# A change to a kernel

A Trainium2 kernel in raw Bass for eight cores. Each change is traced through the code before it is run; then its result is given, and at the end why.

## The inputs

From the reference program:

~~~python
kernel_name = 'mk_adaln_d1_jaxref_1024_45a2c3'
~~~

The reference program's inputs, by name, type and shape, before any split over the cores:

~~~text
L0_attn_X: float32 [8, 2048, 1024]
L0_attn_Wq: float32 [1024, 1024]
L0_attn_Wk: float32 [1024, 1024]
L0_attn_Wv: float32 [1024, 1024]
L0_attn_W_G: float32 [1024, 1024]
L0_attn_W_O: float32 [1024, 1024]
L0_ffn_W1: float32 [1024, 4096]
L0_ffn_b1: float32 [4096]
L0_ffn_quantum_phases: float32 [4096]
L0_ffn_quantum_weights_real: float32 [4096]
L0_ffn_quantum_weights_imag: float32 [4096]
L0_ffn_W2: float32 [4096, 1024]
L0_ffn_b2: float32 [1024]
L0_c: float32 [8, 1024]
L0_wmod: float32 [1024, 6144]
~~~

## The kernel

This version passes the check below. Parts that the changes do not touch are left out, as marked.

~~~python
import numpy as np
import ml_dtypes
from contextlib import ExitStack
import concourse.bass as bass
import concourse.mybir as mybir
from concourse.bass_utils import run_bass_kernel_spmd
F32 = mybir.dt.float32
BF16 = mybir.dt.bfloat16
AF = mybir.ActivationFunctionType
ALU = mybir.AluOpType
AX = mybir.AxisListType
S, D, H, DH = 2048, 1024, 8, 128
DFF = 4096
NT = 4
NHEAD = NT * H
MAGIC = 12582912.0
PI_HI = float(np.float32(3.140625))
PI_LO = float(np.float32(np.pi - 3.140625))
GAMMAS = 1.0 - np.exp2(-5.0 - np.arange(8, dtype=np.float64))
GAMMA_C = [float(g ** 128) for g in GAMMAS]
def host_constants():
    cst = {}
    cst["id_bf"] = np.eye(128, dtype=np.float32).astype(ml_dtypes.bfloat16)
    n = np.arange(128, dtype=np.float64)
    keep = (n[None, :] >= n[:, None])
    cst["keep"] = keep.astype(np.float32)
    cst["cols"] = np.concatenate(
        [np.stack([GAMMAS[h] ** (-n) for h in range(8)], axis=1),
         np.full((128, 1), 1e-5),
         np.stack([1e-6 * 128.0 * GAMMAS[h] ** (-2.0 * n) for h in range(8)], axis=1)],
        axis=1).astype(np.float32)
    return cst
STREAM = [("ca", dk) for dk in range(8)] + [("sa", dk) for dk in range(8)]
N_EARLY = len(STREAM)
STREAM += [("x", 4 + i) for i in range(12)]
N_X = len(STREAM)
STREAM += [("x2", i) for i in range(16)]
ITEM = {key: i for i, key in enumerate(STREAM)}
MODSEG = {"sa": 0, "ca": 1, "ga": 2, "sb": 3, "cb": 4, "gb": 5}
COLUMN = {key: i for i, key in enumerate([(nm, k) for nm in ("ga", "sb", "cb", "gb") for k in range(8)])}
def stream_table():
    slot, nth, behind = [], [], {}
    count, last = [0] * 8, [None] * 8
    for i in range(len(STREAM)):
        s = i % 8 if i < N_EARLY else (i - N_EARLY) % 4 if i < N_X + 8 else (i - N_X) % 2
        slot.append(s)
        nth.append(count[s])
        if last[s] is not None:
            behind[i] = last[s]
        count[s] += 1
        last[s] = i
    return slot, nth, behind
def row_slot_table():
    place = {}
    for k in range(8):
        place[("ga", k)] = k
        place[("wo", k)] = k if k < 4 else k + 4
    for nm in ("sb", "cb"):
        for k in range(8):
            place[(nm, k)] = (0, 1, 8, 9)[k % 4]
    for k in range(8):
        place[("gb", k)] = (2, 3, 0, 1)[k % 4]
    table, count = {}, [0] * 12
    for key, slot in place.items():
        table[key] = (slot, count[slot])
        count[slot] += 1
    return table
WO_ORDER = (4, 5, 0, 1, 2, 3, 6, 7)
def vg_kind(t, j):
    first, second = ("g", "v") if t == 0 else ("v", "g")
    return (first if j < 8 else second), (j % 8) // 4, j % 4
HT_STEP = [[], [], [], [], [], [], [0, 1, 2], [3, 4, 5, 6, 7]]
MOD_STEP = [[], [], [0], [1], [2, 3], [4], [5, 6], [7]]
def bank_table():
    order = [("hT", 0, dk) for dk in range(8)] + [("vg", 0, j) for j in range(16)]
    first = len(order)
    for t in range(NT):
        for j in range(16 if t > 0 else 0):
            order.append(("vg", t, j))
        for s in range(8):
            n = 8 * t + s
            order.append(("q", n))
            order.append(("k", n))
            if t > 0:
                order.append(("wo", t - 1, s))
            if t == 0:
                order += [("hT", 1, dk) for dk in HT_STEP[s]]
    for fk in range(32):
        order.append(("w1", 0, fk))
        if 10 <= fk < 18:
            order.append(("wo", 3, fk - 10))
    wide = order.index(("wo", 3, 7)) + 1
    for t in range(NT):
        if t > 0:
            order += [("w1", t, fk) for fk in range(32)]
        if t == 0:
            order += [("w2", 0, m) for m in range(8)]
        else:
            for m in range(8):
                order.append(("w2", t, m))
    table, count = {}, [0] * 8
    for i, key in enumerate(order):
        b = i % 8 if i < first else (i - first) % 3 if i < wide else (i - wide + 3) % 8
        table[key] = (b, count[b])
        count[b] += 1
    return table, order
def build_program():
    nc = bass.Bass("TRN2", target_bir_lowering=False)
    X_h = nc.dram_tensor("L0_attn_X", [S, D], F32, kind="ExternalInput").ap()
    Wq_h = nc.dram_tensor("Wq_by_head", [D, D], F32, kind="ExternalInput").ap()
    Wk_h = nc.dram_tensor("Wk_by_head", [D, D], F32, kind="ExternalInput").ap()
    Wv_h = nc.dram_tensor("L0_attn_Wv", [D, D], F32, kind="ExternalInput").ap()
    Wg_h = nc.dram_tensor("L0_attn_W_G", [D, D], F32, kind="ExternalInput").ap()
    Wo_h = nc.dram_tensor("L0_attn_W_O", [D, D], F32, kind="ExternalInput").ap()
    W1_h = nc.dram_tensor("L0_ffn_W1", [D, DFF], F32, kind="ExternalInput").ap()
    W2_h = nc.dram_tensor("L0_ffn_W2", [DFF, D], F32, kind="ExternalInput").ap()
    vec_h = nc.dram_tensor("vecs", [128, 128], F32, kind="ExternalInput").ap()
    b2_h = nc.dram_tensor("L0_ffn_b2", [1, D], F32, kind="ExternalInput").ap()
    c_h = nc.dram_tensor("c_row", [1, D], F32, kind="ExternalInput").ap()
    wmT_h = nc.dram_tensor("wmod_T", [6 * D, D], F32, kind="ExternalInput").ap()
    cst_h = {}
    for name, arr in host_constants().items():
        dt = BF16 if arr.dtype == ml_dtypes.bfloat16 else F32
        cst_h[name] = nc.dram_tensor(name, list(arr.shape), dt, kind="ExternalInput").ap()
    x2_h = nc.dram_tensor("x2_scratch", [S, D], F32).ap()
    out_h = nc.dram_tensor("OUT", [S, D], F32, kind="ExternalOutput").ap()
    BASE = 16512
    def at(name, off, shape, dtype=F32):
        return nc.alloc_sbuf_tensor_at(name, shape, dtype, offset=BASE + off)
# ... lines 130 to 134 left out
    wo = at("wo", 65536, [128, 8, 1024], BF16)
# ... lines 136 to 143 left out
    A = 131072
# ... lines 145 to 162 left out
    slots += [at(f"slot{4 + i}", A + 8192 + 4096 * i, [128, 1024]) for i in range(4)]
    rows = [at("row0", 194560, [128, 1024]), at("row1", 202752, [128, 1024]),
            at("row2", 106496, [128, 1024]), at("row3", 110592, [128, 1024])]
    rows += [at(f"row{4 + i}", 65536 + 4096 * i, [128, 1024]) for i in range(4)]
    rows += [at(f"row{8 + i}", 172032 + 4096 * i, [128, 1024]) for i in range(2)]
    rows += [at(f"row{10 + i}", 163840 + 4096 * i, [128, 1024]) for i in range(2)]
    wvf = [at(f"wvf{k}", 65536 + 4096 * k if k < 4 else 98304 + 4096 * (k - 4), [128, 1024])
           for k in range(8)]
    diag = [at("diag0", 77824, [128, 8, 128]), at("diag1", 194560, [128, 8, 128])]
    xres = [at(f"xres{i}", 188416 + 2048 * i, [128, 512]) for i in range(3)]
    quant = at("quant", 188416, [128, 6, 96])
    gb = at("gb", 194560, [128, 1024])
    gbb2 = at("gbb2", 198656, [128, 1024])
    ga = at("ga", 198656, [128, 1024])
    u_b = [at(f"u{i}", 202752 + 1024 * i, [128, 512], BF16) for i in range(2)]
    t_b = [at(f"t{i}", 204800 + 2048 * i, [128, 512]) for i in range(2)]
    C = 208896
    id_bf = at("id_bf_sb", C, [128, 128], BF16)
    ones = at("ones_sb", C + 256, [128, 128])
# ... lines 182 to 203 left out
    gb_c = at("gb_c", C + 2496, [128, 8])
    sgn_c = at("sgn_c", C + 2528, [128, 8])
    dummy = at("dummy", C + 2560, [128, 2])
    b1_c = vecs[:, 0:32]
    hbuf = [hT0, hT1]
    def hT_of(tt):
        return hbuf[tt % 2] if tt < 4 else hT0
    slot_of, nth_of, behind = stream_table()
    row_of = row_slot_table()
    banks, order = bank_table()
    with ExitStack() as ctx:
        def sem(name):
            return ctx.enter_context(nc.semaphore(name))
        psum = [ctx.enter_context(nc.psum_tensor(f"pb{i}", [128, 512], F32)) for i in range(8)]
        s_vecs = sem("s_vecs_loaded")
        s_cols = sem("s_cols_loaded")
        s_keep = sem("s_keep_loaded")
        s_id = sem("s_identity_loaded")
        s_ones = sem("s_ones_written")
        s_b2 = sem("s_b2_loaded")
        s_crow = sem("s_c_row_loaded")
        s_crm = sem("s_c_row_spread_mm")
        s_maskg = sem("s_maskg_built")
        s_x0 = [sem(f"s_x0_{c}_loaded") for c in range(4)]
        s_x0v = sem("s_x0_var_ready")
        s_x0s = sem("s_x0_std_ready")
        s_x0n = sem("s_x0_normalised")
        s_h0 = sem("s_h0_modulated")
        s_ld = [sem(f"s_slot{i}_loaded") for i in range(8)]
        s_cons = sem("s_stream_item_used")
        s_ca1 = sem("s_first_scale_column_ready")
        s_hc = sem("s_h0_scaled")
        s_sab = sem("s_first_shift_spread")
        s_wvf = [sem(f"s_wvf{k}_loaded") for k in range(8)]
        s_vm = sem("s_wv_means_ready")
        s_wvl = sem("s_wv_left_half_centred_dve")
# ... lines 240 to 248 left out
        s_v = sem("s_dve_chain")
# ... lines 250 to 257 left out
        s_bcol = sem("s_second_mod_columns")
        s_wg = [sem(f"s_wg{k}_loaded") for k in range(8)]
        s_wqk = [sem(f"s_wqk_head{h}_loaded") for h in range(8)]
        s_w1 = [sem(f"s_w1q{q}_loaded") for q in range(4)]
        s_w2 = [sem(f"s_w2q{q}_loaded") for q in range(4)]
        s_sc = sem("s_scores_mm")
        s_ktp = sem("s_kT_mm")
        s_mask = sem("s_scores_masked")
        s_ktm = sem("s_kT_copied")
        s_kv = sem("s_kv_mm")
        s_m3 = sem("s_m123_ready")
        s_m4 = sem("s_m4_ready")
        s_mb = sem("s_mb_cast")
        s_mp = sem("s_mp_cast")
        s_av = sem("s_av_mm")
        s_gsq = sem("s_gn_squares")
        s_gstd = sem("s_gn_std")
        s_gated = sem("s_gated_ready")
        s_xl = [sem(f"s_xres{i}_loaded") for i in range(3)]
        s_st = [sem(f"s_xres{i}_stored") for i in range(3)]
        s_l2v = sem("s_ln2_var_ready")
        s_l2s = sem("s_ln2_std_ready")
        s_sin = sem("s_sin_ready")
        s_act = sem("s_act_ready")
        s_outr = sem("s_out_ready")
        s_tr = [sem(f"s_hpre{c}_transposed") for c in range(4)]
        s_gtr = [sem(f"s_gated{i}_transposed") for i in range(3)]
        s_h2 = sem("s_h_modulated_in_place")
        def wait_full(eng, key):
            b, u = banks[key]
            eng.wait_ge(s_full[b], u + 1)
        def wait_copied(eng, key):
            b, u = banks[key]
            eng.wait_ge(s_free[b], u + 1)
        def bank(key):
            return psum[banks[key][0]]
        def sem_full(key):
            return s_full[banks[key][0]]
        def sem_copied(key):
            return s_free[banks[key][0]]
        with nc.Block("blk") as blk:
            @blk.sync
            def _(sync):
                def issue(key):
                    kind, k = key
                    i = ITEM[key]
                    dst = slots[slot_of[i]]
                    if kind in MODSEG:
                        src = wmT_h[MODSEG[kind] * 1024 + k * 128:MODSEG[kind] * 1024 + (k + 1) * 128, :]
                    elif kind == "x":
                        src = X_h[k * 128:(k + 1) * 128, :]
                    else:
                        for e in (2 * k, 2 * k + 1):
                            sync.wait_ge(s_st[e % 3], 16 * (e // 3 + 1))
                        src = x2_h[k * 128:(k + 1) * 128, :]
                    if i in behind:
                        sync.wait_ge(s_cons, behind[i] + 1)
                    sync.dma_start(dst[:, :], src).then_inc(s_ld[slot_of[i]], 16)
                def res_load(n):
                    e = n % 32
                    rows, cs = slice((e // 2) * 128, (e // 2 + 1) * 128), slice((e % 2) * 512, (e % 2 + 1) * 512)
                    if n >= 32:
                        sync.wait_ge(s_st[e % 3], 16 * (e // 3 + 1))
                        src = x2_h[rows, cs]
                    else:
                        src = X_h[rows, cs]
                    sync.dma_start(xres[n % 3][:, :], src).then_inc(s_xl[n % 3], 16)
                def res_store(n):
                    e = n % 32
                    rows, cs = slice((e // 2) * 128, (e // 2 + 1) * 128), slice((e % 2) * 512, (e % 2 + 1) * 512)
                    if n < 32:
                        wait_copied(sync, ("wo", e // 8, e % 8))
                        dst = x2_h[rows, cs]
                    else:
                        sync.wait_ge(s_outr, e + 1)
                        dst = out_h[rows, cs]
                    sync.dma_start(dst, xres[n % 3][:, :]).then_inc(s_st[n % 3], 16)
                    if 3 <= n + 2 < 64:
                        sync.wait_ge(s_st[(n - 1) % 3], 16 * ((n - 1) // 3 + 1))
                        res_load(n + 2)
                def transposed(tt):
                    for c in range(4):
                        last = ("x", 4 * tt + c) if tt < 4 else ("x2", 4 * (tt - 4) + c)
                        sync.wait_ge(s_cons, ITEM[last] + 1)
                        sync.dma_start_transpose(hT_of(tt)[:, :, c * 128:(c + 1) * 128], hpre[:, c, :]
                                                 ).then_inc(s_tr[c], 16)
                def gated_transposed(n):
                    sync.wait_ge(s_gated, n + 1)
                    if n % 8 == 0 and n >= 16:
                        wait_full(sync, ("wo", n // 8 - 2, 7))
                    sync.dma_start_transpose(
                        gT[(n // 8) % 2][:, n % 8, :].rearrange("p (c d) -> p c d", c=4),
                        gated[n % 3][:, :, :].rearrange("p c d -> p (c d)")).then_inc(s_gtr[n % 3], 16)
                def first_x(c):
                    sync.dma_start(x0[c][:, :], X_h[c * 128:(c + 1) * 128, :]).then_inc(s_x0[c], 16)
                for c in range(4):
                    first_x(c)
                for dk in range(8):
                    issue(("ca", dk))
                for dk in range(8):
                    if dk < 4:
                        sync.wait_ge(s_wg[4 + dk], 16)
                    issue(("sa", dk))
                for k in range(8):
                    if k == 4:
                        sync.wait_ge(s_x0n, 4)
                    sync.dma_start(wvf[k][:, :], Wv_h[k * 128:(k + 1) * 128, :]).then_inc(s_wvf[k], 16)
                for c in range(4):
                    sync.wait_ge(s_wqk[c], 32)
                    issue(("x", 4 + c))
                sync.wait_ge(s_qdone, 1)
                for n in range(3):
                    res_load(n)
                for n in range(2):
                    gated_transposed(n)
                for c in range(4):
                    issue(("x", 8 + c))
                for n in range(2, 8):
                    gated_transposed(n)
                wait_full(sync, ("k", 7))
                sync.wait_ge(s_wod, 8)
                transposed(2)
                for g in range(8):
                    if g >= 2:
                        gated_transposed(6 + g)
                    res_store(g)
                    if g % 2 == 0:
                        issue(("x", 12 + g // 2))
                for n in (14, 15):
                    gated_transposed(n)
                wait_full(sync, ("k", 15))
                transposed(3)
                for g in range(8):
# ... lines 391 to 395 left out
                for n in (22, 23):
                    gated_transposed(n)
                wait_full(sync, ("k", 23))
                transposed(4)
                for g in range(8):
# ... lines 401 to 409 left out
                for t in range(NT):
                    if 1 <= t < 3:
                        for c in range(4):
                            issue(("x2", 4 * t + 4 + c))
                    for m in range(8):
                        if t < 3 and m == 0:
                            wait_full(sync, ("w1", t, 31))
                            transposed(5 + t)
                        res_store(32 + 8 * t + m)
                for i in range(3):
                    sync.wait_ge(s_st[i], 16 * len(range(i, 64, 3)))
            @blk.gpsimd
            def _(gpsimd):
                def head_weights(h):
                    for dst, src in ((wq, Wq_h), (wk, Wk_h)):
                        gpsimd.dma_start(dst[:, h, :, :], src[h * 128:(h + 1) * 128, :]
                                         ).then_inc(s_wqk[h], 16)
                def centre_right(k):
                    gpsimd.wait_ge(s_vm, k + 1)
                    gpsimd.tensor_tensor(wv[:, k, 512:1024].rearrange("p (h d) -> p h d", h=4),
                                         wvf[k][:, 512:1024].rearrange("p (h d) -> p h d", h=4),
                                         vmean[:, k, 4:8].unsqueeze(2).to_broadcast([128, 4, 128]),
                                         ALU.add).then_inc(s_wvp, 1)
                def row_load(nm, k):
                    slot, _ = row_of[(nm, k)]
                    if nm in MODSEG:
                        src = wmT_h[MODSEG[nm] * 1024 + k * 128:MODSEG[nm] * 1024 + (k + 1) * 128, :]
                    else:
                        src = Wo_h[k * 128:(k + 1) * 128, :]
                    gpsimd.dma_start(rows[slot][:, :], src).then_inc(s_lr[slot], 16)
                def summed(nm, k):
                    gpsimd.wait_ge(s_col, COLUMN[(nm, k)] + 1)
                def w1_block(q, dk):
                    gpsimd.dma_start(w1[q][:, dk, :],
                                     W1_h[dk * 128:(dk + 1) * 128, q * 1024:(q + 1) * 1024]
                                     ).then_inc(s_w1[q], 16)
                def w2_block(q, f):
                    fk = 8 * q + f
                    gpsimd.dma_start(w2[q][:, f, :], W2_h[fk * 128:(fk + 1) * 128, :]).then_inc(s_w2[q], 16)
# ... lines 449 to 480 left out
                def hpre_free(tt):
                    for c in range(4):
                        gpsimd.wait_ge(s_tr[c], 16 * (tt - 1))
# ... lines 484 to 489 left out
                for k in range(8):
# ... lines 491 to 493 left out
                    row_load("cb", k)
                wait_full(gpsimd, ("wo", 1, 7))
                for k in range(2):
                    row_load("gb", k)
                for k in range(2, 4):
                    summed("cb", k + 2)
                    row_load("gb", k)
                for k in range(4, 8):
                    summed("gb", k - 4)
                    row_load("gb", k)
                for dk in range(8):
                    wait_full(gpsimd, ("vg", 3, 7 + dk))
                    w1_block(0, dk)
                gpsimd.dma_start(gbb2[:, :], b2_h.to_broadcast([128, D])).then_inc(s_b2, 16)
                for h in range(8):
                    wait_full(gpsimd, ("q", 24 + h))
                    w1_block(1, h)
                    w1_block(2, h)
                for h in range(8):
                    wait_full(gpsimd, ("w1", 0, h) if h > 0 else ("k", 31))
                    w1_block(3, h)
                gpsimd.wait_ge(s_gated, 32)
                for f in range(8):
                    wait_full(gpsimd, ("w1", 0, f + 8))
                    w2_block(0, f)
                gpsimd.wait_ge(s_cons, ITEM[("x2", 7)] + 1)
                for f in range(8):
                    wait_full(gpsimd, ("w1", 0, f + 16))
                    w2_block(1, f)
                wait_full(gpsimd, ("wo", 3, 7))
                for f in range(8):
                    wait_full(gpsimd, ("w1", 0, f + 24))
                    w2_block(2, f)
                for f in range(8):
                    w2_block(3, f)
            @blk.tensor
            def _(tensor):
                pos = [0]
                def take(key):
                    assert order[pos[0]] == key, (order[pos[0]], key)
                    pos[0] += 1
                    b, u = banks[key]
                    if u > 0:
                        tensor.wait_ge(s_free[b], u)
                    return psum[b]
                def transposes_h(tt, dk):
                    p = take(("hT", tt, dk))
                    if dk == 0:
                        tensor.wait_ge(s_cons, ITEM[("x", 4 * tt + 3)] + 1)
                    for c in range(4):
                        mm = tensor.matmul(p[:, c * 128:(c + 1) * 128], hpre[:, c, dk * 128:(dk + 1) * 128],
                                           id_bf[:, :], start=True, stop=True)
                    mm.then_inc(sem_full(("hT", tt, dk)), 1)
                def first_transposes():
                    p = [take(("hT", 0, dk)) for dk in range(8)]
                    for c in range(4):
                        tensor.wait_ge(s_x0n, c + 1)
                        for dk in range(8):
                            mm = tensor.matmul(p[dk][:, c * 128:(c + 1) * 128],
                                               hpre[:, c, dk * 128:(dk + 1) * 128],
                                               id_bf[:, :], start=True, stop=True)
                            if c == 3:
                                mm.then_inc(sem_full(("hT", 0, dk)), 1)
# ... lines 557 to 596 left out
                def gate_rows(i):
                    t = 1 if i == 0 else 4
                    tensor.wait_ge(s_diag, i + 1)
                    tensor.wait_ge(s_mask, 8 * t)
                    tensor.wait_ge(s_ktm, 8 * t)
                    for half in range(2):
                        tensor.matmul(psum[3 + half][:, :], ones[:, :], diag[i][:, 4 * half:4 * half + 4, :],
                                      start=True, stop=True).then_inc(s_rowf, 1)
# ... lines 605 to 618 left out
                def proj(name, wt, n):
                    t, h = n // 8, n % 8
                    p = take((name, n))
                    if t == 0:
                        tensor.wait_ge(s_wqk[h], 32)
                    for dk in range(8):
                        mm = tensor.matmul(p[:, :], wt[:, h, dk, :], hT_of(t)[:, dk, :],
                                           start=(dk == 0), stop=(dk == 7))
                    mm.then_inc(sem_full((name, n)), 1)
# ... lines 628 to 681 left out
                def out_proj(t, g):
                    c, half = g // 2, g % 2
                    p = take(("wo", t, g))
                    if g == 0:
                        for i in range(3):
                            tensor.wait_ge(s_gtr[i], 16 * len(range(i, 8 * t + 8, 3)))
                        if t == 0:
                            tensor.wait_ge(s_wod, 8)
                    for h in range(8):
                        mm = tensor.matmul(p[:, :], gT[t % 2][:, h, c * 128:(c + 1) * 128],
                                           wo[:, h, half * 512:(half + 1) * 512],
                                           start=(h == 0), stop=(h == 7))
                    mm.then_inc(sem_full(("wo", t, g)), 1)
                def tail(t, j):
                    n0 = 8 * t
                    if j == 0:
                        skt(n0 + 7)
                    elif j == 1:
                        av(n0 + 6)
                        kv(n0 + 7)
                    elif j == 3:
                        av(n0 + 7)
                def w2_part(p, m, fks, first, last):
                    c, half = m // 2, m % 2
                    for fk in fks:
                        mm = tensor.matmul(p[:, :], act[:, fk, c * 128:(c + 1) * 128],
                                           w2[fk // 8][:, fk % 8, half * 512:(half + 1) * 512],
                                           start=(first and fk == fks[0]), stop=(last and fk == fks[-1]))
                    return mm
# ... lines 711 to 792 left out
            def _(scalar):
                def hT_copy(tt, dk):
                    key = ("hT", tt, dk)
                    wait_full(scalar, key)
                    scalar.activation(hT_of(tt)[:, dk, :], bank(key)[:, :], AF.Identity,
                                      bias=sa_c[:, dk:dk + 1], scale=ca_c[:, dk:dk + 1]
                                      ).then_inc(sem_copied(key), 1)
                def modulate(tt, dk):
                    sc, bi = (ca_c, sa_c) if tt < 4 else (cb_c, sb_c)
                    if dk == 0:
                        for c in range(4):
                            scalar.wait_ge(s_tr[c], 16 * (tt - 1))
                        if tt == 4:
                            scalar.wait_ge(s_bcol, 1)
                    scalar.activation(hT_of(tt)[:, dk, :], hT_of(tt)[:, dk, :], AF.Identity,
                                      bias=bi[:, dk:dk + 1], scale=sc[:, dk:dk + 1]).then_inc(s_h2, 1)
                def first_scale(dk):
                    scalar.wait_ge(s_ca1, dk + 1)
                    wait_copied(scalar, ("hT", 0, dk))
                    scalar.activation(hT1[:, dk, :], hT0[:, dk, :], AF.Copy, scale=ca_c[:, dk:dk + 1]
                                      ).then_inc(s_hc, 1)
                def first_modulate(dk):
                    scalar.wait_ge(s_cons, ITEM[("sa", dk)] + 1)
                    scalar.wait_ge(s_hc, dk + 1)
                    scalar.activation(hT0[:, dk, :], hT0[:, dk, :], AF.Identity,
                                      bias=sa_c[:, dk:dk + 1], scale=ca_c[:, dk:dk + 1]).then_inc(s_h0, 1)
                def centre_left(k):
                    scalar.wait_ge(s_vm, k + 1)
                    for h in range(4):
                        op = scalar.activation(wv[:, k, h * 128:(h + 1) * 128], wvf[k][:, h * 128:(h + 1) * 128],
                                               AF.Identity, bias=vmean[:, k, h:h + 1])
                    op.then_inc(s_wva, 1)
                def gate_copy(i, dst):
                    for half in range(2):
                        scalar.wait_ge(s_rowf, 2 * i + half + 1)
                        scalar.activation(dst[:, half * 512:(half + 1) * 512], psum[3 + half][:, :], AF.Copy
                                          ).then_inc(s_rowc, 1)
                def vg_copy(t, j):
                    w, half, c = vg_kind(t, j)
                    key = ("vg", t, j)
                    if t > 0 and j == 8:
                        scalar.wait_ge(s_gated, 8 * t)
                    wait_full(scalar, key)
                    dst = v_sb if w == "v" else g_sb
                    scalar.activation(dst[:, c, half * 512:(half + 1) * 512], bank(key)[:, :],
                                      AF.Copy if w == "v" else AF.Silu).then_inc(sem_copied(key), 1)
                def k_copy(n):
                    key = ("k", n)
                    wait_full(scalar, key)
                    scalar.activation(kring[n % 2][:, :, :], bank(key)[:, :], AF.Copy
                                      ).then_inc(sem_copied(key), 1)
                def ktm_copy(n):
                    scalar.wait_ge(s_ktp, n + 1)
                    scalar.activation(ktm[n % 2][:, :, :], psum[4][:, :], AF.Copy,
                                      scale=cols[:, n % 8:n % 8 + 1]).then_inc(s_ktm, 1)
                def squares(n):
                    p = psum[6 + n % 2]
                    scalar.wait_ge(s_av, n + 1)
                    for c in range(4):
                        op = scalar.activation(junk[:, c, :], p[:, c * 128:(c + 1) * 128], AF.Square,
                                               accum_out=ss[:, n % 2, c:c + 1])
                    op.then_inc(s_gsq, 1)
                    scalar.wait_ge(s_gsq, n + 1)
                    scalar.activation(gstd[:, n % 2, :], ss[:, n % 2, :], AF.Sqrt,
                                      bias=cols[:, 9 + n % 8:10 + n % 8], scale=1.0 / 128.0
                                      ).then_inc(s_gstd, 1)
                def m4_cast(n):
                    h = n % 8
                    scalar.wait_ge(s_m4, n + 1)
                    scalar.activation(mp[:, h, :], mst[:, h, :], AF.Copy, scale=GAMMA_C[h]
                                      ).then_inc(s_mp, 1)
                def m_cast(n):
                    scalar.wait_ge(s_m3, n + 1)
                    scalar.activation(mb[:, :, :], chain[n % 2][:, :, :], AF.Copy,
                                      scale=GAMMA_C[n % 8]).then_inc(s_mb, 1)
                def ln_std(b):
                    scalar.wait_ge(s_lnv, b)
                    scalar.activation(stdA[:, :], mvA[:, :, 1], AF.Sqrt, bias=cols[:, 8:9]
                                      ).then_inc(s_lns, 1)
                def ln2_std(t):
                    scalar.wait_ge(s_l2v, 4 * (t + 1))
                    scalar.activation(std2[:, 4 * t:4 * t + 4], mv2[:, 4 * t:4 * t + 4, 1], AF.Sqrt,
                                      bias=cols[:, 8:9]).then_inc(s_l2s, 1)
# ... lines 876 to 889 left out
                def tail_behind(t, j):
                    if j == 1:
                        m_cast(8 * t + 7)
# ... lines 893 to 978 left out
            def _(vector):
                chained = [0]
                def after(inst):
                    chained[0] += 1
                    inst.then_inc(s_v, 1)
                    vector.wait_ge(s_v, chained[0])
                def loaded(key):
                    i = ITEM[key]
                    vector.wait_ge(s_ld[slot_of[i]], 16 * (nth_of[i] + 1))
                    return slots[slot_of[i]]
                def quantum_args():
                    x, k, r = [quant[:, i, :] for i in (0, 1, 2)]
                    th, b1 = vecs[:, 32:64], vecs[:, 0:32]
                    vector.tensor_copy(x[:, 0:32], th)
                    vector.tensor_scalar(x[:, 32:64], th, float(np.pi / 2), None, ALU.add)
                    after(vector.scalar_tensor_tensor(x[:, 64:96], b1, 0.1, th, ALU.mult, ALU.add))
                    after(vector.tensor_scalar(k, x, float(1.0 / np.pi), MAGIC, ALU.mult, ALU.add))
                    after(vector.tensor_scalar(k, k, MAGIC, None, ALU.subtract))
                    after(vector.scalar_tensor_tensor(r, k, -PI_HI, x, ALU.mult, ALU.add))
                    after(vector.scalar_tensor_tensor(r, k, -PI_LO, r, ALU.mult, ALU.add))
                    vector.sem_inc(s_qarg, 1)
                def quantum_signs():
                    k, r, p, sg = [quant[:, i, :] for i in (1, 2, 3, 5)]
                    after(vector.tensor_scalar(p, k, 0.5, MAGIC, ALU.mult, ALU.add))
                    after(vector.tensor_scalar(p, p, MAGIC, None, ALU.subtract))
                    after(vector.scalar_tensor_tensor(p, p, -2.0, k, ALU.mult, ALU.add))
                    after(vector.scalar_tensor_tensor(p, p, -2.0, p, ALU.mult, ALU.mult))
                    after(vector.tensor_scalar(sg, p, 1.0, None, ALU.add))
                    vector.tensor_copy(be_c[:, :], r[:, 64:96])
                def quantum_amplitude():
                    sc, sg = quant[:, 4, :], quant[:, 5, :]
                    wr, wi = vecs[:, 64:96], vecs[:, 96:128]
                    vector.wait_ge(s_qsin, 1)
                    after(vector.tensor_mul(sc[:, 0:64], sc[:, 0:64], sg[:, 0:64]))
                    vector.tensor_mul(sc[:, 0:32], sc[:, 0:32], wi)
                    after(vector.tensor_mul(sc[:, 32:64], sc[:, 32:64], wr))
                    after(vector.tensor_add(sc[:, 0:32], sc[:, 0:32], sc[:, 32:64]))
                    after(vector.scalar_tensor_tensor(sc[:, 0:32], sc[:, 0:32], 0.1, wi, ALU.mult, ALU.mult))
                    after(vector.tensor_mul(ap_c[:, :], sc[:, 0:32], sg[:, 64:96]))
                    vector.sem_inc(s_qdone, 1)
                def ln_stats(srcs, part=range(4)):
                    for c in part:
                        x = srcs(c)
                        vector.bn_stats(st6[:, c, 0, :], x[:, 0:512])
                        op = vector.bn_stats(st6[:, c, 1, :], x[:, 512:1024])
                    if 3 not in part:
                        return
                    after(op)
                    for c in range(4):
                        op = vector.bn_aggr(mvA[:, c, :], st6[:, c, :, :])
                    op.then_inc(s_lnv, 1)
                def ln_normalise(b, srcs, used, part=range(4)):
                    if 0 in part:
                        vector.wait_ge(s_lns, b)
                        after(vector.reciprocal(rstdA[:, :], stdA[:, :]))
                        if b <= 2:
                            wait_full(vector, ("hT", b - 1, 7))
                    for c in part:
                        if b == 3:
                            vector.wait_ge(s_tr[c], 16)
                        vector.tensor_scalar(hpre[:, c, :], srcs(c)[:, :], mvA[:, c, 0:1], rstdA[:, c:c + 1],
                                             ALU.subtract, ALU.mult).then_inc(used, 1)
                def ln2_reciprocal(t):
                    vector.wait_ge(s_l2s, t + 1)
                    after(vector.reciprocal(rstd2[:, 4 * t:4 * t + 4], std2[:, 4 * t:4 * t + 4]))
                def ln2_normalise(t, c):
                    i = 4 * t + c
                    vector.wait_ge(s_tr[c], 16 * (t + 2))
                    x = loaded(("x2", i))
                    vector.tensor_scalar(hpre[:, c, :], x[:, :], mv2[:, i, 0:1], rstd2[:, i:i + 1],
                                         ALU.subtract, ALU.mult).then_inc(s_cons, 1)
                def first_stats(c):
                    vector.wait_ge(s_x0[c], 16)
                    vector.bn_stats(st6[:, c, 0, :], x0[c][:, 0:512])
                    after(vector.bn_stats(st6[:, c, 1, :], x0[c][:, 512:1024]))
                    after(vector.bn_aggr(mvA[:, c, :], st6[:, c, :, :]))
                    vector.sem_inc(s_x0v, 1)
                def first_normalise(c):
                    vector.wait_ge(s_x0s, c + 1)
                    after(vector.reciprocal(rstdA[:, c:c + 1], stdA[:, c:c + 1]))
                    vector.tensor_scalar(hpre[:, c, :], x0[c][:, :], mvA[:, c, 0:1], rstdA[:, c:c + 1],
                                         ALU.subtract, ALU.mult).then_inc(s_x0n, 1)
                def first_column(name, dk, dst):
                    x = loaded((name, dk))
                    vector.scalar_tensor_tensor(x[:, :], x[:, :], 1.0, silu_r[:, :], ALU.mult, ALU.mult,
                                                accum_out=dst[:, dk:dk + 1]).then_inc(s_cons, 1)
                    vector.wait_ge(s_cons, ITEM[(name, dk)] + 1)
                def scale_column(dk):
                    first_column("ca", dk, ca_c)
                    vector.tensor_scalar(ca_c[:, dk:dk + 1], ca_c[:, dk:dk + 1], 1.0, None, ALU.add
                                         ).then_inc(s_ca1, 1)
                def shift_column(dk):
                    first_column("sa", dk, sa_c)
                    vector.tensor_copy(sa_b[:, dk, :], sa_c[:, dk:dk + 1].to_broadcast([128, 128])
                                       ).then_inc(s_sab, 1)
                def row_loaded(nm, k):
                    slot, nth = row_of[(nm, k)]
                    vector.wait_ge(s_lr[slot], 16 * (nth + 1))
                    return rows[slot]
                def mod_column(nm, k, dst):
                    x = row_loaded(nm, k)
                    vector.scalar_tensor_tensor(x[:, :], x[:, :], 1.0, silu_r[:, :], ALU.mult, ALU.mult,
                                                accum_out=dst[:, k:k + 1]).then_inc(s_col, 1)
                def clamp_column(nm, col, dg):
                    vector.wait_ge(s_col, COLUMN[(nm, 7)] + 1)
                    after(vector.tensor_scalar(sgn_c[:, :], col[:, :], 0.0, 0.5, ALU.is_ge, ALU.subtract))
                    after(vector.scalar_tensor_tensor(col[:, :], col[:, :], 2.0, sgn_c[:, :], ALU.mult, ALU.mult))
                    after(vector.tensor_scalar(col[:, :], col[:, :], 0.25, 2.0, ALU.max, ALU.mult))
                    after(vector.tensor_mul(col[:, :], sgn_c[:, :], col[:, :]))
                    vector.tensor_mul(dg[:, :, :], id_bf[:, :].unsqueeze(1).to_broadcast([128, 8, 128]),
                                      col[:, :].unsqueeze(2).to_broadcast([128, 8, 128])).then_inc(s_diag, 1)
                def wo_scale(k):
                    x = row_loaded("wo", k)
                    vector.tensor_mul(wo[:, k, :], x[:, :], ga[:, :]).then_inc(s_wod, 1)
                def wv_means(k):
                    mean = vmean[:, k, :]
                    vector.wait_ge(s_wvf[k], 16)
                    after(vector.tensor_reduce(mean, wvf[k][:, :].rearrange("p (h d) -> p h d", h=8),
                                               AX.X, ALU.add))
                    vector.tensor_scalar(mean, mean, -1.0 / 128.0, None, ALU.mult).then_inc(s_vm, 1)
                def centre_left(k):
                    vector.wait_ge(s_vm, k + 1)
                    vector.tensor_add(wv[:, k, 0:512].rearrange("p (h d) -> p h d", h=4),
                                      wvf[k][:, 0:512].rearrange("p (h d) -> p h d", h=4),
                                      vmean[:, k, 0:4].unsqueeze(2).to_broadcast([128, 4, 128])
                                      ).then_inc(s_wvl, 1)
                def first_v_copy(j):
                    key = ("vg", 0, j)
                    _, half, c = vg_kind(0, j)
                    wait_full(vector, key)
                    vector.tensor_copy(v_sb[:, c, half * 512:(half + 1) * 512], bank(key)[:, :]
                                       ).then_inc(sem_copied(key), 1)
                def second_modulate(dk):
                    key = ("hT", 1, dk)
                    wait_full(vector, key)
                    vector.tensor_scalar(hT1[:, dk, :], bank(key)[:, :], ca_c[:, dk:dk + 1], sa_c[:, dk:dk + 1],
                                         ALU.mult, ALU.add).then_inc(sem_copied(key), 1)
                def q_copy(n):
                    key = ("q", n)
                    wait_full(vector, key)
                    vector.tensor_copy(qring[n % 3][:, :, :],
                                       bank(key)[:, :].rearrange("p (c d) -> p c d", c=4)
                                       ).then_inc(sem_copied(key), 1)
                def mask(n):
                    h = n % 8
                    vector.wait_ge(s_sc, n + 1)
                    vector.tensor_mul(abuf[n % 2][:, :, :],
                                      psum[3][:, :].rearrange("p (c d) -> p c d", c=4),
                                      maskg[:, h, :].unsqueeze(1).to_broadcast([128, 4, 128])
                                      ).then_inc(s_mask, 1)
                def states(n):
# ... lines 1130 to 1136 left out
                    for c in range(4 if t < 3 else 3):
                        dst = ch[:, c, :] if c < 3 else mst[:, h, :]
                        kv = psum[5][:, c * 128:(c + 1) * 128]
                        if t == 0 and c == 0:
                            op = vector.tensor_copy(dst, kv)
                        else:
                            src = mst[:, h, :] if c == 0 else ch[:, c - 1, :]
                            op = vector.scalar_tensor_tensor(dst, src, GAMMA_C[h], kv, ALU.mult, ALU.add)
                        if c < 2:
                            after(op)
                        elif c == 2:
                            op.then_inc(s_m3, 1)
                            if t < 3:
# ... lines 1150 to 1158 left out
                    for c in range(4):
                        op = vector.scalar_tensor_tensor(gated[n % 3][:, c, :],
                                                         psum[6 + n % 2][:, c * 128:(c + 1) * 128],
                                                         grs[:, n % 2, c:c + 1],
                                                         g_sb[:, c, h * 128:(h + 1) * 128],
                                                         ALU.mult, ALU.mult)
                    op.then_inc(s_gated, 1)
                def residual(t, g):
                    key, n = ("wo", t, g), 8 * t + g
                    xr = xres[n % 3]
                    wait_full(vector, key)
                    vector.wait_ge(s_xl[n % 3], 16 * (n // 3 + 1))
                    vector.tensor_add(xr[:, :], bank(key)[:, :], xr[:, :]).then_inc(sem_copied(key), 1)
                    wait_copied(vector, key)
                    op = vector.bn_stats(st6w[:, g % 2, :], xr[:, :])
                    if g % 2 == 1:
                        after(op)
                        vector.bn_aggr(mv2[:, 4 * t + g // 2, :], st6w[:, :, :]).then_inc(s_l2v, 1)
                def tail(t, j):
                    n0 = 8 * t
                    if j == 0:
                        mask(n0 + 7)
                        if t >= 1:
                            ln2_reciprocal(t - 1)
                    elif j == 1:
                        states(n0 + 7)
                        gate(n0 + 6)
                    elif j == 3:
                        gate(n0 + 7)
                def from_stream(t):
                    return lambda c: loaded(("x", 4 * t + c))
                def in_slots(t):
                    return lambda c: slots[slot_of[ITEM[("x", 4 * t + c)]]]
                first_stats(0)
                for c in range(1, 4):
# ... lines 1194 to 1215 left out
                for t in range(NT):
# ... lines 1217 to 1248 left out
                    for s in range(8):
# ... lines 1250 to 1268 left out
                        if t == 2 and s % 2 == 1:
                            mod_column("cb", s // 2, cb_c)
                        if t == 3 and s in (1, 3):
                            mod_column("gb", 6 + s // 2, gb_c)
                for t in range(NT):
                    if t == 2:
                        ln2_reciprocal(3)
                    for fk in range(32):
                        key, n = ("w1", t, fk), 32 * t + fk
                        if t == 0:
                            tail(3, fk)
                        tb = t_b[n % 2]
                        if n >= 2:
                            vector.wait_ge(s_act, n - 1)
                        vector.wait_ge(s_sin, n + 1)
                        vector.scalar_tensor_tensor(tb[:, :], u_b[n % 2][:, :], ap_c[:, fk:fk + 1],
                                                    bank(key)[:, :], ALU.mult, ALU.add
                                                    ).then_inc(sem_copied(key), 1)
                        wait_copied(vector, key)
                        vector.tensor_scalar(act[:, fk, :], tb[:, :], b1_c[:, fk:fk + 1], 0.0,
                                             ALU.add, ALU.max).then_inc(s_act, 1)
                        if t == 0 and 10 <= fk < 18:
                            residual(3, fk - 10)
                        if t == 0 and fk == 4:
                            clamp_column("gb", gb_c, diag[1])
                        if t == 0 and 5 <= fk < 9:
                            ln2_normalise(1, fk - 5)
                        if t == 0 and fk == 20:
                            vector.wait_ge(s_b2, 16)
                            vector.wait_ge(s_rowc, 4)
                            vector.tensor_mul(gbb2[:, :], gbb2[:, :], gb[:, :]).then_inc(s_gbb2, 1)
                        if 1 <= t < 3 and fk in (20, 22, 24, 26):
                            ln2_normalise(t + 1, (fk - 20) // 2)
                    for m in range(8):
                        key, e = ("w2", t, m), 8 * t + m
                        n, cs = 32 + e, slice((m % 2) * 512, (m % 2 + 1) * 512)
                        tb, xr = t_b[m % 2], xres[n % 3]
                        if e == 0:
                            vector.wait_ge(s_gbb2, 1)
                        vector.wait_ge(s_xl[n % 3], 16 * (n // 3 + 1))
                        after(vector.tensor_add(xr[:, :], xr[:, :], gbb2[:, cs]))
                        wait_full(vector, key)
                        vector.tensor_mul(tb[:, :], bank(key)[:, :], gb[:, cs]).then_inc(sem_copied(key), 1)
                        wait_copied(vector, key)
                        vector.tensor_add(xr[:, :], xr[:, :], tb[:, :]).then_inc(s_outr, 1)
    return nc
_CACHED = {}
def kernel(**inputs):
    nc = _CACHED.get("nc")
# ... lines 1318 to 1321 left out
    def f32(k):
        return np.ascontiguousarray(np.asarray(inputs[k]))
    def columns(a, n):
        return np.asarray(a).reshape(n, 128).T
    X, Cc = f32("L0_attn_X"), f32("L0_c")
    base = {}
# ... lines 1328 to 1349 left out
~~~

## The check

Each version is built for the chip and then run in the instruction-level simulator with its race detector on. The run must end, and the outputs must be finite and agree with the reference within bounds. A version can fail by a data race, a semaphore race, a deadlock, NaN or inf, wrong values, a read of memory that it has not written, or a refusal by the build. The simulator fills memory that was never written with NaN and refuses most reads of bytes that still belong to an earlier tile. The race detector takes semaphore waits and drains, with what follows from them, as order. Queue order serves between TensorE's matmuls and transposes, except in the row-tile case below; on another engine it does not order a compute instruction's write after an earlier compute instruction's read, whatever the distance. It also counts as data races, when nothing orders them, two engines on one PSUM bank and 32-partition quadrant, reads included; two matmuls from different row tiles of one tiling mode into one bank and quadrant; and two Pool instructions in which different Q7 cores both read or both write the same 16 partitions, the cores being counted from each operand's start partition. A wait on an engine's compute instruction covers its earlier compute instructions. Most reads of SBUF or PSUM bytes last written under another tensor's name are refused, padding included.

## Change 1, to the kernel above

~~~diff
--- before.py
+++ after.py
@@ -65,6 +65,9 @@
         table[key] = (slot, count[slot])
         count[slot] += 1
     return table
+def xres_table():
+    place = [n % 5 if n < 32 else (n - 32) % 3 for n in range(64)]
+    return place, [place[:n].count(place[n]) for n in range(64)]
 WO_ORDER = (4, 5, 0, 1, 2, 3, 6, 7)
 def vg_kind(t, j):
     first, second = ("g", "v") if t == 0 else ("v", "g")
@@ -169,7 +172,7 @@
     wvf = [at(f"wvf{k}", 65536 + 4096 * k if k < 4 else 98304 + 4096 * (k - 4), [128, 1024])
            for k in range(8)]
     diag = [at("diag0", 77824, [128, 8, 128]), at("diag1", 194560, [128, 8, 128])]
-    xres = [at(f"xres{i}", 188416 + 2048 * i, [128, 512]) for i in range(3)]
+    xres = [at(f"xres{i}", 188416 + 2048 * i if i < 3 else 192512 + 2048 * i, [128, 512]) for i in range(5)]
     quant = at("quant", 188416, [128, 6, 96])
     gb = at("gb", 194560, [128, 1024])
     gbb2 = at("gbb2", 198656, [128, 1024])
@@ -210,6 +213,7 @@
         return hbuf[tt % 2] if tt < 4 else hT0
     slot_of, nth_of, behind = stream_table()
     row_of = row_slot_table()
+    xr_of, xr_nth = xres_table()
     banks, order = bank_table()
     with ExitStack() as ctx:
         def sem(name):
@@ -273,8 +277,8 @@
         s_gsq = sem("s_gn_squares")
         s_gstd = sem("s_gn_std")
         s_gated = sem("s_gated_ready")
-        s_xl = [sem(f"s_xres{i}_loaded") for i in range(3)]
-        s_st = [sem(f"s_xres{i}_stored") for i in range(3)]
+        s_xl = [sem(f"s_xres{i}_loaded") for i in range(5)]
+        s_st = [sem(f"s_xres{i}_stored") for i in range(5)]
         s_l2v = sem("s_ln2_var_ready")
         s_l2s = sem("s_ln2_std_ready")
         s_sin = sem("s_sin_ready")
@@ -298,6 +302,8 @@
         with nc.Block("blk") as blk:
             @blk.sync
             def _(sync):
+                def stored(n):
+                    sync.wait_ge(s_st[xr_of[n]], 16 * (xr_nth[n] + 1))
                 def issue(key):
                     kind, k = key
                     i = ITEM[key]
@@ -308,7 +314,7 @@
                         src = X_h[k * 128:(k + 1) * 128, :]
                     else:
                         for e in (2 * k, 2 * k + 1):
-                            sync.wait_ge(s_st[e % 3], 16 * (e // 3 + 1))
+                            stored(e)
                         src = x2_h[k * 128:(k + 1) * 128, :]
                     if i in behind:
                         sync.wait_ge(s_cons, behind[i] + 1)
@@ -317,11 +323,11 @@
                     e = n % 32
                     rows, cs = slice((e // 2) * 128, (e // 2 + 1) * 128), slice((e % 2) * 512, (e % 2 + 1) * 512)
                     if n >= 32:
-                        sync.wait_ge(s_st[e % 3], 16 * (e // 3 + 1))
+                        stored(e)
                         src = x2_h[rows, cs]
                     else:
                         src = X_h[rows, cs]
-                    sync.dma_start(xres[n % 3][:, :], src).then_inc(s_xl[n % 3], 16)
+                    sync.dma_start(xres[xr_of[n]][:, :], src).then_inc(s_xl[xr_of[n]], 16)
                 def res_store(n):
                     e = n % 32
                     rows, cs = slice((e // 2) * 128, (e // 2 + 1) * 128), slice((e % 2) * 512, (e % 2 + 1) * 512)
@@ -331,9 +337,17 @@
                     else:
                         sync.wait_ge(s_outr, e + 1)
                         dst = out_h[rows, cs]
-                    sync.dma_start(dst, xres[n % 3][:, :]).then_inc(s_st[n % 3], 16)
-                    if 3 <= n + 2 < 64:
-                        sync.wait_ge(s_st[(n - 1) % 3], 16 * ((n - 1) // 3 + 1))
+                    sync.dma_start(dst, xres[xr_of[n]][:, :]).then_inc(s_st[xr_of[n]], 16)
+                    if 5 <= n + 3 < 32:
+                        stored(n - 2)
+                        res_load(n + 3)
+                    elif n == 31:
+                        for m in (30, 31, 27):
+                            stored(m)
+                        for m in range(32, 35):
+                            res_load(m)
+                    elif 35 <= n + 2 < 64:
+                        stored(n - 1)
                         res_load(n + 2)
                 def transposed(tt):
                     for c in range(4):
@@ -376,6 +390,8 @@
                     gated_transposed(n)
                 wait_full(sync, ("k", 7))
                 sync.wait_ge(s_wod, 8)
+                for n in (3, 4):
+                    res_load(n)
                 transposed(2)
                 for g in range(8):
                     if g >= 2:
@@ -416,8 +432,8 @@
                             wait_full(sync, ("w1", t, 31))
                             transposed(5 + t)
                         res_store(32 + 8 * t + m)
-                for i in range(3):
-                    sync.wait_ge(s_st[i], 16 * len(range(i, 64, 3)))
+                for n in range(61, 64):
+                    stored(n)
             @blk.gpsimd
             def _(gpsimd):
                 def head_weights(h):
@@ -504,7 +520,6 @@
                 for dk in range(8):
                     wait_full(gpsimd, ("vg", 3, 7 + dk))
                     w1_block(0, dk)
-                gpsimd.dma_start(gbb2[:, :], b2_h.to_broadcast([128, D])).then_inc(s_b2, 16)
                 for h in range(8):
                     wait_full(gpsimd, ("q", 24 + h))
                     w1_block(1, h)
@@ -516,6 +531,9 @@
                 for f in range(8):
                     wait_full(gpsimd, ("w1", 0, f + 8))
                     w2_block(0, f)
+                for n in (28, 29):
+                    gpsimd.wait_ge(s_st[xr_of[n]], 16 * (xr_nth[n] + 1))
+                gpsimd.dma_start(gbb2[:, :], b2_h.to_broadcast([128, D])).then_inc(s_b2, 16)
                 gpsimd.wait_ge(s_cons, ITEM[("x2", 7)] + 1)
                 for f in range(8):
                     wait_full(gpsimd, ("w1", 0, f + 16))
@@ -1165,9 +1183,9 @@
                     op.then_inc(s_gated, 1)
                 def residual(t, g):
                     key, n = ("wo", t, g), 8 * t + g
-                    xr = xres[n % 3]
+                    xr = xres[xr_of[n]]
                     wait_full(vector, key)
-                    vector.wait_ge(s_xl[n % 3], 16 * (n // 3 + 1))
+                    vector.wait_ge(s_xl[xr_of[n]], 16 * (xr_nth[n] + 1))
                     vector.tensor_add(xr[:, :], bank(key)[:, :], xr[:, :]).then_inc(sem_copied(key), 1)
                     wait_copied(vector, key)
                     op = vector.bn_stats(st6w[:, g % 2, :], xr[:, :])
@@ -1293,7 +1311,7 @@
                             clamp_column("gb", gb_c, diag[1])
                         if t == 0 and 5 <= fk < 9:
                             ln2_normalise(1, fk - 5)
-                        if t == 0 and fk == 20:
+                        if t == 0 and fk == 27:
                             vector.wait_ge(s_b2, 16)
                             vector.wait_ge(s_rowc, 4)
                             vector.tensor_mul(gbb2[:, :], gbb2[:, :], gb[:, :]).then_inc(s_gbb2, 1)
@@ -1302,10 +1320,10 @@
                     for m in range(8):
                         key, e = ("w2", t, m), 8 * t + m
                         n, cs = 32 + e, slice((m % 2) * 512, (m % 2 + 1) * 512)
-                        tb, xr = t_b[m % 2], xres[n % 3]
+                        tb, xr = t_b[m % 2], xres[xr_of[n]]
                         if e == 0:
                             vector.wait_ge(s_gbb2, 1)
-                        vector.wait_ge(s_xl[n % 3], 16 * (n // 3 + 1))
+                        vector.wait_ge(s_xl[xr_of[n]], 16 * (xr_nth[n] + 1))
                         after(vector.tensor_add(xr[:, :], xr[:, :], gbb2[:, cs]))
                         wait_full(vector, key)
                         vector.tensor_mul(tb[:, :], bank(key)[:, :], gb[:, cs]).then_inc(sem_copied(key), 1)
~~~

### Trace

1. Hunks in order.
- `xres_table` places tile n in slot n % 5 for n < 32 and in slot (n - 32) % 3 after that, with a per-slot use count.
- `xres` grows to five tiles. Slots 0..2 are unchanged; slots 3 and 4 sit at 198656 and 200704.
- `s_xl` and `s_st` grow to five semaphores each, and `stored(n)` waits for the store of tile n.
- `issue`, `res_load` and `res_store` use the table. The lookahead is three tiles for n < 29, there is a block at n == 31, and then two tiles.
- Sync loads tiles 3 and 4 after `s_wod` reaches 8. The closing waits become tiles 61..63.
- GpSimd moves the `gbb2` load behind `w2_block(0, f)` and behind the stores of tiles 28 and 29.
- Vector: `residual` and the w2 loop use the table, and the `gbb2` multiply moves from fk 20 to fk 27.

2. Space. Each tile is 512 * 4 = 2048 bytes. Slot 3 is 192512 + 6144 = 198656..200704 and slot 4 is 200704..202752. Together they cover exactly `ga` and `gbb2` (both 198656..202752). `gb` and `diag1` end at 198656, and `row1` and `u0` start at 202752. So the new overlaps among the printed names are with `ga` and `gbb2` only.

3. Do the loads of tiles 3 and 4 meet a live `ga`? `ga` is read by `wo_scale`, whose multiply carries `.then_inc(s_wod, 1)`. Sync runs `sync.wait_ge(s_wod, 8)` just before `for n in (3, 4): res_load(n)`. All eight reads are therefore complete, and so is the `gate_copy` write that they consumed. Closed by that wait.

4. Table by hand. Tiles 0..4 go to slots 0..4. At n = 2 the store is followed by `stored(0)` and `res_load(5)` into slot 0. At n = 15: `stored(13)`, then tile 18 into slot 3, and 13 % 5 = 3. At n = 28: `stored(26)`, then tile 31 into slot 1. n = 29 and n = 30 load nothing. n = 31 loads tiles 32, 33 and 34 into slots 0, 1 and 2. n = 32 gives 34, below 35, so nothing. n = 33 waits for tile 32 and loads tile 35 into slot 0. n = 61 loads tile 63. Every tile is loaded once.

5. Semaphore counts. Slot 0 holds tiles 0, 5, ..., 30 (seven uses), so tile 32 is its use 7 and `residual` or the w2 loop waits for 16 * 8. Slot 2 holds 2, 7, ..., 27 (six), so tile 34 waits for 16 * 7. A slot's next load follows the full store count of the tile before, so no two transfers on one of these semaphores are in flight together. The final waits on tiles 61, 62 and 63 name slots 2, 0 and 1; the last stores of slots 3 and 4 are tiles 28 and 29, which GpSimd awaits. Nothing miscounts.

6. Can a reload overwrite a tile that Vector still reads? In `residual` the add carries `sem_copied(key)`, then comes `wait_copied(vector, key)`, and only then `vector.bn_stats(st6w[:, g % 2, :], xr[:, :])`. So the signal that releases `res_store(n)` fires before that tile's `bn_stats`. For the steady loop, `res_load(n + 3)` reuses the slot of n - 2, and sync has already waited for the add of tile n, which follows the `bn_stats` of n - 2 on Vector. A wait on an engine's compute instruction covers its earlier compute instructions, so tiles up to 28 in the loop are ordered.

7. The n == 31 block is different. Sync waits for the add of tile 31 and issues its store. It then waits for the stores of 30, 31 and 27, runs `res_load(32)` (which adds `stored(0)`) and `res_load(33)` (which adds `stored(1)`). Tile 33 goes to slot 1, which is tile 31's slot. The `bn_stats` of tile 31 comes after the add of 31 on Vector, and `bn_stats` itself carries no increment; the later `after(op)` and `s_l2v` are not awaited here. The store only reads the tile, so its completion says nothing about Vector's read. The DMA write into `xres[1]` and Vector's read of `xres[1]` are unordered. Before the change, tile 33 went to slot 0 (tile 30's), and tile 30's `bn_stats` was covered by the add of 31.

8. Could left-out sync lines close step 7? The loads sit inside `res_store(31)` directly behind the store, so no line can come between them. A line ahead of it would have to wait for residual 31's `bn_stats` or for something issued after it; nothing printed suggests one.

9. The same question for `gbb2`. GpSimd waits for `stored(28)` and `stored(29)`, then writes 198656..202752. Tile 29 is slot 4, 200704..202752. The store of 29 is released by the add of 29, and the `bn_stats` of 29 (t = 3, g = 5, at fk 15) follows that add. GpSimd's earlier waits are `s_gated` at 32 and `wait_full` on w1 up to 15. The latter are TensorE signals and do not cover the read. Tile 28's `bn_stats` precedes the add of 29 and is covered; tile 29's is not. This is a second unordered pair, in the region that the change newly shares.

10. Timing. The Trainium skill's DMA engine page gives roughly 2 µs of fixed cost per DMA, dominated by completion, so the `bn_stats` will usually finish first and values would likely be right. That is no ordering: for a DMA write against Vector's read, the detector accepts only semaphore waits and drains, with what follows from them. The store's semaphore establishes that the store's data landed, not that Vector finished.

11. Does the later `gbb2` load block progress? It needs w1 up to 15 and the stores of 28 and 29, which come from the residuals at fk 14 and 15. The multiply waits at fk 27, beyond both, and `s_gbb2` is wanted only at e == 0 of the w2 loop. No cycle appears among the printed lines.

12. Weighing. Placement, counts and progress hold. Two DMA writes lack an order after the last `bn_stats` of the slot they overwrite: `gbb2` over tile 29 and tile 33 over tile 31. The first is likely met first in time. Both hold on every schedule, since no edge exists. The forecast is a data race in SBUF.

Verdict before the run: it fails with a data race (chance of passing: 6 in 100).

### Result

The version failed with a data race.

~~~text
RaceCondition: Single-core race (core 0)
WRITE(gbb2_127) without proper synchronization with prior op READ(xres4_124) which is DVE instruction #661, but this WRITE is only synchronized with DVE instructions through #660. The current op is SDMA packets on SWDGE queue 0 (qPoolDynamic) engines 0,1,2,3,4,5,6,7,8,9,10,11,12,13,14,15 (#104 on engine 0).
Prior Instruction I-8395 : DVE BNStats out=[dt.float32@st6w_149_set+6:[[12, 128], [1, 6]]] in=[dt.float32@xres4_124_set:[[512, 128], [1, 512]]]  update:S[s_dve_chain]++1
Current Instruction I-910 :  PL DMACopy out=[dt.float32@gbb2_127_set:[[1024, 128], [1, 1024]]] in=[dt.float32@L0_ffn_b2_set:[[0, 128], [1, 1024]]] queue=qPoolDynamic mode=Copy oob_is_err=True cce_op=AluOpType.bypass single_packet=False ant_dge_precooked=False  update:S[s_b2_loaded]+=16
~~~

## Trying a fix

Step 9 found this pair: the `gbb2` write, I-910, waits through DVE #660, the add of tile 29, while #661, I-8395, is its `bn_stats` read of `xres4`. Step 7 names the same slip for tile 31. `s_l2v` at 15 and 16 covers both reads.

~~~diff
--- before.py
+++ after.py
@@ -343,4 +343,5 @@
                         res_load(n + 3)
                     elif n == 31:
+                        sync.wait_ge(s_l2v, 16)
                         for m in (30, 31, 27):
                             stored(m)
@@ -532,4 +533,5 @@
                     wait_full(gpsimd, ("w1", 0, f + 8))
                     w2_block(0, f)
+                gpsimd.wait_ge(s_l2v, 15)
                 for n in (28, 29):
                     gpsimd.wait_ge(s_st[xr_of[n]], 16 * (xr_nth[n] + 1))
~~~

Each odd `g` adds one to `s_l2v`, so 3 * 4 + 5 // 2 + 1 = 15 and 3 * 4 + 7 // 2 + 1 = 16 follow the last reads of tiles 29 and 31. Vector needs neither awaited load to reach those signals, and they come before fk 27, so no cycle appears. Later increments follow the counted ones on Vector. The remaining risk is a fault behind the first, in the left-out sync lines or the smaller w2 ring. Chance of passing: 88 in 100.

The patched version passed the check.

The run confirms that the version with both waits passes; the patched version was not run on a chip. It cures the fault with real order and keeps the five slots. The awaited signals sit on `bn_aggr`, one instruction past each `bn_stats`. The wait at 16 mends step 7's pair, which no run reported or tested alone, so its need rests on the code.

## Why change 1 failed

The rule is the check's own: a wait on an engine's compute instruction covers that instruction and its earlier compute instructions, so a store released by the add says nothing of the `bn_stats` behind it. Before the change no `xres` tile lay under `gbb2`, since the three slots ended at 194560, and tile 33 reused the slot of tile 30, whose `bn_stats` the awaited add of tile 31 covered.

On a chip the hazard is real, since the engines are unsynchronized and the store's semaphore reports only the store. The store's roughly 2 µs fixed cost would usually let the short `bn_stats` finish first, so wrong statistics are possible but unlikely (not run).

The trace in hindsight. Step 9 decided it: it names the pair that the message prints. Step 7's second pair is not in the message; the patched version orders it too, with `sync.wait_ge(s_l2v, 16)`, but no run shows that pair reported.

One statement in step 7 is false: "`bn_stats` itself carries no increment". For odd g, as for tile 31 (g = 7), `after(op)` puts `inst.then_inc(s_v, 1)` on the `bn_stats` itself. The step's conclusion stands, because in the printed lines only Vector waits on `s_v`. Step 8 rested partly on left-out lines.

To carry over. When a buffer is newly laid over a tile, or its reload distance shrinks, find each engine's last read of the tile and check that the overwriting DMA is ordered, directly or through other waits, after that read or, for a compute read, after a later compute instruction of the same engine; a store's completion released by the preceding add does not cover a later `bn_stats`.
